# A change to a kernel

A Trainium2 kernel in Tile. Each change is traced through the code before it is run; then its result is given, and at the end why.

## The inputs

The reference program's inputs, by name, type and shape:

~~~text
L0_attn_x: float32 [1, 2048, 512]
L0_attn_w_qkv: float32 [1536, 512]
L0_attn_b_qkv: float32 [1536]
L0_attn_w_out: float32 [512, 512]
L0_attn_b_out: float32 [512]
L0_ffn_gate_W_packed: int32 [4096, 256]
L0_ffn_gate_scales: float32 [4096, 16]
L0_ffn_up_W_packed: int32 [4096, 256]
L0_ffn_up_scales: float32 [4096, 16]
L0_ffn_down_W_packed: int32 [512, 2048]
L0_ffn_down_scales: float32 [512, 128]
~~~

## The kernel

This version passes the check below. Parts that the changes do not touch are left out, as marked.

~~~python
import itertools
import math
from contextlib import ExitStack
import concourse.bass as bass
import concourse.tile as tile
from concourse import mybir
from concourse.masks import make_identity
from concourse._compat import with_exitstack
F32 = mybir.dt.float32
F16 = mybir.dt.float16
BF16 = mybir.dt.bfloat16
U32 = mybir.dt.uint32
I32 = mybir.dt.int32
AF = mybir.ActivationFunctionType
ALU = mybir.AluOpType
AX = mybir.AxisListType
P = 128
S = 2048
D = 512
H = 16
HD = 32
NT = S // P
NB = S // 512
NG = 8
NPAIR = H // 2
# ... lines 26 to 31 stand in the diff
    nc = tc.nc
    PSUM = bass.MemoryType.PSUM
    const = ctx.enter_context(tc.tile_pool(name="const", bufs=1))
    res = ctx.enter_context(tc.tile_pool(name="res", bufs=1))
    small = ctx.enter_context(tc.tile_pool(name="small", bufs=2))
    store = ctx.enter_context(tc.tile_pool(name="store", bufs=1, space=bass.MemoryType.DRAM))
    ps_one = ctx.enter_context(tc.tile_pool(name="ps_one", bufs=7, space=PSUM))
    ps_acc = ctx.enter_context(tc.tile_pool(name="ps_acc", bufs=1, space=PSUM))
    wts = ctx.enter_context(tc.tile_pool(name="wts", bufs=2))
    def weights(nm):
        return wts.tile([P, 7 * 512], F32, tag="w", name=nm)
    xquad = [res.tile([P, 4, D], F32, tag=f"xq{t}", name=f"xq{t}") for t in range(NT // 4)]
    xpair = [xquad[t // 2][:, 2 * (t % 2) : 2 * (t % 2) + 2, :] for t in range(NT // 2)]
    xs = [xpair[t // 2][:, t % 2, :] for t in range(NT)]
    def load_x(tb):
        for t in range(4 * tb, 4 * tb + 4):
# ... lines 48 to 57 left out
    class Norm:
        def __init__(
            self, phase, tb, t_out, temp, on_act=(0, 1, 2, 3), on_pool=(), moments_on_act=False, power=False
        ):
            nm = f"{phase}_{tb}"
            tiles = [xs[4 * tb + i] for i in range(4)]
# ... lines 64 to 66 left out
            if moments_on_act:
                total, square = column("total"), column("square")
                def sums():
                    for i in range(4):
                        nc.scalar.activation(temp(f"sum_{nm}_{i}"), tiles[i], AF.Identity, accum_out=total[:, i : i + 1])
                    nc.scalar.activation(total, total, AF.Identity, scale=-1.0 / D)
                def squares():
                    for i in range(4):
                        nc.scalar.activation(
                            temp(f"sq_{nm}_{i}"), tiles[i], AF.Square, bias=total[:, i : i + 1],
# ... lines 77 to 86 left out
            def scales():
                if power:
                    if moments_on_act:
                        nc.gpsimd.tensor_scalar(rstd, square, 1.0 / D, EPS, ALU.mult, ALU.add)
# ... lines 91 to 93 left out
                    if moments_on_act:
# ... lines 95 to 98 left out
                else:
                    nc.scalar.activation(rstd, mv[:, :, 1], AF.Sqrt, bias=eps)
# ... lines 101 to 104 left out
            xn = [None] * 4
            def normalize(i):
                xn[i] = temp(f"xn_{nm}_{i}")
                if i in on_act:
                    nc.scalar.activation(xn[i], tiles[i], AF.Identity, bias=nbias[:, i : i + 1], scale=rstd[:, i : i + 1])
                else:
                    eng = nc.gpsimd if i in on_pool else nc.vector
                    eng.tensor_scalar(xn[i], tiles[i], mv[:, i, 0:1], rstd[:, i : i + 1], ALU.subtract, ALU.mult)
            def transpose(i):
                xnv = xn[i].rearrange("t (jc p b) -> t jc b p", jc=2, b=2)
                pt = ps_one.tile([P, 4, P], F32, tag="one", name=f"pt_{nm}_{i}")
                for k in range(4):
                    nc.tensor.transpose(pt[:, k, :], xnv[:, k // 2, k % 2, :], ident)
                nc.scalar.copy(t_out[:, :, i * P : (i + 1) * P], pt)
# ... lines 119 to 123 left out
        def steps(self):
            first, second = self.moments
            def rest():
                second()
                self.scales()
            return [first, rest] + self.tiles()
# ... lines 130 to 132 left out
    def x_transposed(phase, tb):
        return res.tile([P, 4, 512], F32, tag=f"xT{tb}", name=f"xT_{phase}_{tb}")
    kept, kept_sums = {}, {}
    def ffn(phase, finish, behind, loads, ready=(), first_w=None):
        with tc.tile_pool(name=f"w{phase}", bufs=1) as wp, tc.tile_pool(name=f"dq{phase}", bufs=1) as dq, tc.tile_pool(
            name=f"act{phase}", bufs=1
        ) as ap:
            def load_codes(m, g, h):
                nm = f"{phase}_{m}_{g}_{h}"
                pk = dq.tile([P, 512], I32, tag="pk", name=f"pk_{nm}", bufs=2)
                sc = dq.tile([P, 512], F32, tag="sc", name=f"sc_{nm}", bufs=2)
                if m < 2:
                    cols = slice(256 * h, 256 * h + 256)
                    nc.sync.dma_start(out=pk.rearrange("p (c n) -> p c n", c=2), in_=packed[m][g][:, :, cols])
                    for c in range(2):
                        nc.sync.dma_start(
                            out=sc[:, bass.ts(c, 256)],
# ... lines 150 to 179 left out
            class Rows:
# ... lines 181 to 189 left out
                def steps(self, m):
                    w = self.w[:, m]
                    a11, a21, a12, a22, s3, s2, s4 = [w[:, i] for i in range(7)]
                    eng = nc.gpsimd
                    return dequant_steps(
                        m, self.g, self.h, *self.codes[m],
                        lambda b: w[:, :4, b, :],
                    ) + [
                        lambda: eng.tensor_tensor(s3, a11, a21, ALU.subtract),
                        lambda: eng.tensor_tensor(s2, a22, s3, ALU.subtract),
                        lambda: eng.tensor_tensor(a21, a21, a22, ALU.add),
                        lambda: eng.tensor_tensor(s4, a12, s2, ALU.subtract),
                    ]
                def keep(self):
                    keep((self.g, self.h), self.flat)
                def inner_sums(self):
                    key = self.g, self.h
                    kept_sums[key] = store.tile([P, 4, 7, P], F32, tag=f"kept_sums_{key}", name=f"kept_sums_{key}")
                    steps = []
# ... lines 209 to 227 left out
            xT, xsum = {}, {}
            def token_sums(tp):
                eng = nc.vector
# ... lines 231 to 234 left out
                t3, t2, t4 = [t[:, i] for i in range(3)]
# ... lines 236 to 241 left out
            def token_factors(tp):
                b1, b2, t = xT[2 * tp], xT[2 * tp + 1], xsum[tp]
                b11, b21, t1, b22 = b1[:, 0:2, :], b1[:, 2:4, :], b2[:, 0:2, :], b2[:, 2:4, :]
                t3, t2, t4 = [t[:, i] for i in range(3)]
# ... lines 246 to 255 left out
            def slot(g, rows, tp, sums, fill, rate, groups=()):
# ... lines 257 to 271 left out
                for m, done in ((0, gelu), (1, gated)):
# ... lines 273 to 277 left out
                    for i in ORDER:
                        ps = ps_one.tile([P, 512], F32, tag="one", name=f"{names[m]}{i}_{nm}")
# ... lines 280 to 313 left out
            def down_pieces(g, tp, wd, inter):
# ... lines 315 to 317 left out
                eng, parts = (nc.gpsimd, 2) if phase == 1 else (nc.vector, 1)
# ... lines 319 to 329 left out
                b11, t1, b21, b22, t3, t2, t4 = [wd[:, i] for i in range(7)]
                b = [None, b11, b21, b22, t4, t1, t2, t3]
                u = {}
                def piece(i, q):
                    nm = f"{phase}_{g}_{tp}_{q}"
                    ps = ps_one.tile([P, 2, 256], F32, tag="one", name=f"po{i}_{nm}")
                    for j in range(2):
                        for k in range(2):
                            nc.tensor.matmul(
                                ps[:, j, :], lhsT=a[i][:, k, bass.ts(2 * q + j, P)], rhs=b[i][:, k, :],
                                start=(k == 0), stop=(k == 1),
                            )
                    x1, x2 = xpair[4 * tp + q], xpair[4 * tp + 2 + q]
                    x11, x12, x21, x22 = [x_[:, :, h : h + 256] for x_ in (x1, x2) for h in (0, 256)]
                    def from_bank(dst, other):
                        stt(dst, ps, 0.5, other, ALU.mult, ALU.add)
                    adder = nc.vector if (g, tp, q) == (NG - 1, 1, 1) else nc.gpsimd
                    def add(dst, other):
                        adder.tensor_tensor(dst, dst, other, ALU.add)
                    def done(second, half, x_):
                        if g == NG - 1:
                            finish(8 * tp + 2 * q + 4 * second, half, x_)
                    def copied(key, bufs):
                        u[key, q] = ap.tile([P, 2, 256], F32, tag=f"d{key}", name=f"d{key}_{nm}", bufs=bufs)
                        nc.scalar.mul(u[key, q], ps, 0.5)
                    if i == 1:
                        copied(2, 2)
                    elif i == 2:
                        from_bank(x11, x11)
                        add(x11, u[2, q])
                        done(0, 0, x11)
                    elif i == 4:
                        from_bank(x21, x21)
                    elif i == 6:
                        from_bank(u[2, q], u[2, q])
                    elif i == 5:
                        copied(4, 1)
                        from_bank(x22, x22)
                        add(u[4, q], u[2, q])
                    elif i == 7:
                        from_bank(u[2, q], u[2, q])
                        add(x21, u[2, q])
                        done(1, 0, x21)
                        add(x22, u[2, q])
                        done(1, 1, x22)
                    else:
                        from_bank(u[4, q], u[4, q])
                        add(x12, u[4, q])
                        done(0, 1, x12)
                order = [(i, q) for q in range(2) for i in (1, 2, 4)] + [(i, q) for q in range(2) for i in (6, 5, 7, 3)]
                return sums, [lambda i=i, q=q: piece(i, q) for i, q in order]
            def down_steps(wd, g):
                steps = []
                for c in range(2):
                    steps += dequant_steps(2, g, c, *load_codes(2, g, c), lambda b, c=c: wd[:, 2 * c : 2 * c + 2, b, :])
                b11, b12, b21, b22, t3, t2, t4 = [wd[:, i] for i in range(7)]
                eng = nc.gpsimd
# ... lines 387 to 395 left out
            def normed(nm):
                return ap.tile([P, D], F32, tag="xn", name=nm, bufs=2)
# ... lines 398 to 401 left out
            if phase == 1:
# ... lines 403 to 409 left out
                n1 = Norm(
                    "f1", 1, xT[1], lambda nm: ap.tile([P, D], F32, tag=tags.pop(), name=nm, bufs=2),
# ... lines 412 to 431 left out
            fill = ([], [])
            for g in range(NG):
# ... lines 434 to 457 left out
                fill = down_pieces(g, 0, wd, [first[0], last[0]])
# ... lines 459 to 471 left out
                fill = down_pieces(g, 1, wd, [first[1], last[1]])
# ... lines 473 to 487 left out
    NP = len(problems) // 2
# ... lines 489 to 515 left out
    def second_ffn(finish, ready, slots):
        with tc.tile_pool(name="w2", bufs=1) as wp, tc.tile_pool(name="act2", bufs=1) as ap:
# ... lines 518 to 530 left out
            class Tokens:
# ... lines 532 to 537 left out
                def sums(self, x):
                    t3, t2, t4 = [self.ys[:, x, k, :] for k in range(3)]
# ... lines 540 to 543 left out
                def inner(self, t, eng=nc.vector):
# ... lines 545 to 549 left out
                    t3, t2, t4 = [self.ys[:, 2 * t : 2 * t + n, k, :] for k in range(3)]
# ... lines 551 to 561 left out
                def factors(self, i):
                    x = (None, 0, 1, 3, 6, 2, 5, 4)[i]
                    v = self.operand(x)
                    t1, t2, t3, t4 = self.sums(x)
                    return [None, v[:, 0, :256], v[:, 1, :256], v[:, 1, 256:], t4, t1, t2, t3]
            outs = {}
            def pair(n, tokens, pieces, hooks):
# ... lines 569 to 572 left out
                def bank(k):
                    return ps_one.tile([P, 2, 256], F32, tag="one", name=f"{k}_{nm}")
# ... lines 575 to 590 left out
                step = 0
# ... lines 592 to 627 left out
            def recombine(n):
                sums, gelus, gated = [], [], []
                half = n // NP
                for g, h, i in pair_of(n):
# ... lines 632 to 634 left out
                    def done(row, second, t, g=g, h=h):
                        gelus.append(lambda: nc.scalar.activation(t[:, 0, :], t[:, 0, :], AF.Gelu_apprx_tanh))
                        def gate():
                            key = half, g, h, second
                            if key not in inter:
                                inter[key] = ap.tile(
                                    [P, 2, 512], F32, tag=f"i{h}{second}", name=f"inter_f2_{half}_{g}_{h}_{second}",
                                    bufs=1 if h == second == 1 else 2,
# ... lines 643 to 670 left out
            def down(half, g):
# ... lines 672 to 684 left out
                def piece(i, q):
# ... lines 686 to 692 left out
                    ps = banks[key]
# ... lines 694 to 737 left out
            class Later:
# ... lines 739 to 749 left out
                def scales(self):
                    eng = nc.gpsimd
# ... lines 752 to 760 left out
                def transpose(self, i):
                    xnv = self.x[i].rearrange("t (jc p b) -> t jc b p", jc=2, b=2)
                    pt = ps_one.tile([P, 4, P], F32, tag="one", name=f"pt_later_{i}")
                    for k in range(4):
                        nc.tensor.transpose(pt[:, k, :], xnv[:, k // 2, k % 2, :], ident)
                    nc.scalar.copy(self.tiles[i // 4][:, :, (i % 4) * P : (i % 4 + 1) * P], pt)
# ... lines 767 to 770 left out
            def at(half, n, step, *steps):
                hooks.setdefault((half * NP + n, step), []).extend(steps)
# ... lines 773 to 796 left out
            t3, t2, t4, _ = outer_sums(*ready, nc.vector)
# ... lines 798 to 801 left out
            at(1, 0, 1, t2)
# ... lines 803 to 813 left out
            pieces = []
            for n in range(2 * NP + 1):
                mine = {k: hooks.pop((n, k), []) for k in range(7)}
                sums, gelus, gated = recombine(n - 1) if n else ([], [], [])
                for k, steps in zip((2, 5, 6) if n == NP else (1, 4, 6), (sums, gelus, gated)):
                    mine[k] = steps + mine[k]
                if n == 2 * NP:
                    pieces.pop(0)()
                    for f in sums + gelus:
                        f()
                    for piece in (pieces.pop(0), pieces.pop(1)):
                        piece()
                    for f in gated + down_sums[:2]:
                        f()
                    for piece in (pieces.pop(0), pieces.pop(0)):
                        piece()
                    for f in down_sums[2:]:
                        f()
                    for piece in pieces:
                        piece()
                    break
                if n + 4 < 2 * NP:
                    mine[6].append(call(fetch, slot(n + 4), pair_of(n + 4)))
                due = n % 7
                plan = [[], []]
                if pieces:
                    for k, f in enumerate(down_sums):
                        if due == (1, 1, 2, 3)[k]:
                            mine[(2, 5, 2, 2)[k]].append(f)
                    take = {NP - 1: 2, NP: 3, 2 * NP - 1: 1}.get(n, (1, 1, 2, 2, 2, 2, 4)[due])
                    mid = (take + 1) // 2
                    plan = [pieces[:mid], pieces[mid:take]]
                    del pieces[:take]
                pair(n, tokens, plan if any(plan) else None, mine)
                if n == NP + 6:
                    for q in range(2):
                        residual[q] = res.tile([P, 4, D], F32, tag=f"xq{q}", name=f"xq_second_{q}")
                        nc.sync.dma_start(out=residual[q].rearrange("p t n -> p (t n)"), in_=away[:, q, :])
                if due == 6:
                    assert len(pieces) == {NP - 1: 2, 2 * NP - 1: 3}.get(n, 0)
                    down_sums, new = down(n // NP, n % NP // 7)
                    pieces += new
    def attention(xT, xT_f, wqk_wv, next_w):
        with tc.tile_pool(name="aw", bufs=1) as aw, tc.tile_pool(name="qk", bufs=1) as qkp, tc.tile_pool(
            name="pp", bufs=4
        ) as pp, tc.tile_pool(name="an", bufs=2) as an:
            wqk_sb, wv_sb, bv_sb = qkv_views(wqk_wv)
            wo_bo = weights("wo_bo")
            wo_sb = wo_bo[:, : 4 * D].rearrange("p (u n) -> p u n", u=4)
            bo_sb = wo_bo[:, 4 * D : 5 * D]
            mrow = wo_bo[:, 5 * D :].bitcast(BF16)
# ... lines 865 to 869 left out
            nc.gpsimd.memset(mask_f, 0.0)
            nc.gpsimd.affine_select(
                out=mask_f[:, 3 * P :], in_=mask_f[:, 3 * P :], compare_op=ALU.is_ge, fill=MASKED, base=0,
                pattern=[[-1, P]], channel_multiplier=1,
            )
            mask_k = aw.tile([P, P], F32, tag="mask_k", name="mask_k")
            nc.gpsimd.memset(mask_k, 0.0)
            nc.gpsimd.affine_select(
                out=mask_k, in_=mask_k, compare_op=ALU.is_ge, fill=MASKED, base=0, pattern=[[1, P]], channel_multiplier=-1
            )
            bqk_sb = aw.tile([P, 2, NQ], F32, tag="bqk", name="bqk_sb")
            nc.sync.dma_start(out=bqk_sb, in_=bqk)
            nc.sync.dma_start(out=wo_sb, in_=wo)
# ... lines 883 to 932 stand in the diff
                    nc.tensor.matmul(
                        po, lhsT=attnT[u][:, bass.ts(t, P)], rhs=wo_sb[:, u, :], start=True, stop=True
                    )
                    nc.vector.tensor_tensor(xs[t], po, xs[t], ALU.add)
                return [lambda t=t: piece(t) for t in range(NT)]
            def quadrant(p, a):
                r = 2 * (p % 2) + a
                return slice(HD * r, HD * r + HD)
            later, divisions = [], {}
            def at(steps, piece):
                divisions.setdefault(now + steps, []).append(piece)
            pending, avs = [], [None]
            def run_later(now):
                while later and later[0][0] <= now:
                    later.pop(0)[1]()
            def around(g, whole, diagonal):
                n = len(whole) if g + 1 < NB else len(whole) // 2
                return whole[:n] + diagonal + whole[n:]
            def maxima(p):
                q, k = qT[(p // 2) % 2], kT[(p // 2) % 2]
                for g in range(NB):
                    parts = an.tile([P, 2, 4, g + 1], F32, tag=f"parts{g}", name=f"parts_{p}_{g}")
                    whole = [(i, kb) for i in range(4) for kb in range(g)]
                    steps = around(g, whole, [(i, g) for i in (3, 2, 1, 0)])
                    for i, kb in steps:
                        n = 512 if kb < g else (i + 1) * P
                        ps = [None, None]
                        def matmuls(a):
                            r = quadrant(p, a)
                            ps[a] = ps_one.tile([P, 512], F32, tag="one", name=f"pm_{p}_{g}_{i}_{kb}_{a}")
                            nc.tensor.matmul(
                                ps[a][:, :n], lhsT=q[r, bass.ts(4 * g + i, P)], rhs=k[r, kb * 512 : kb * 512 + n],
                                start=True, stop=True,
                            )
                        def rest(a, now):
                            most, scores = parts[:, a, i, kb : kb + 1], ps[a][:, :n]
                            if kb == g:
                                nc.vector.tensor_tensor_reduce(
                                    scores, scores, mask_f[:, 512 - n :], 1.0, MASKED, ALU.add, ALU.max, accum_out=most
                                )
                            else:
                                nc.vector.tensor_reduce(most, scores, AX.X, ALU.max)
                            if a == 1 and (i, kb) == steps[-1]:
                                finish(now)
# ... lines 977 to 983 stand in the diff
                                nc.gpsimd.tensor_copy(piece, left)
                                if j < 2:
                                    nxt = an.tile([P, 2, 4], F32, tag=f"left{j}", name=f"left{j}_{p}_{g}")
# ... lines 987 to 998 stand in the diff
            attnT = {}
            def attend(p, width):
                if p % 2 == 0:
                    attnT[p // 2] = an.tile([P, S], F32, tag="attnT", name=f"attnT_{p // 2}", bufs=3)
                dst = attnT[p // 2]
                def order(g):
                    return around(g, list(range(4 * g)), list(range(4 * g, 4 * g + 4)))
                def columns(product, operand, off, **kw):
                    for a in range(2):
                        for h in range(2):
                            group = slice(HD * (2 * a + h), HD * (2 * a + h) + HD)
                            if off <= h * P:
                                dst_ = avs[0][group, product, :].rearrange("p (x n) -> p x n", x=2)
                                rhs = operand[:, a, :].rearrange("p (x y n) -> p x y n", x=2, y=2)[:, :, h, :]
                            elif off <= (2 + h) * P:
# ... lines 1014 to 1017 left out
                            lhsT = ones_f if product else kw["v"][:, HD * a : HD * a + HD]
# ... lines 1019 to 1021 left out
                two, summing, summed = [], [], []
                def denominators():
                    for operand, off in summed.pop(0):
                        columns(1, operand, off)
                def values(g, n, off, pt):
                    c = order(g)[n]
                    if n == 0:
                        avs[0] = ps_acc.tile([P, 2, 256], F32, tag="acc", name=f"av_{p}_{g}")
                    columns(0, pt, off, v=vals[:, c, p % 4, :], start=(n == 0))
                    last = n + 1 == len(order(g))
                    if (n > 0 and n % 2 == 0) or last:
                        denominators()
                    if last:
# ... lines 1035 to 1041 stand in the diff
                            for r in range(4):
                                nc.sync.dma_start(out=flat[r : r + 1, :], in_=both[HD * r : HD * r + 1, 1, :])
                            nc.sync.dma_start(out=packs, in_=flat.rearrange("a (j n) -> (a j) n", j=4))
                        def inverse():
                            nc.vector.reciprocal(packs, packs)
                            back = store.tile([4, 256], F32, tag=f"back{g % 2}", name=f"back_{p}_{g}")
                            nc.sync.dma_start(out=back.rearrange("a (j n) -> (a j) n", j=4), in_=packs)
                            for r in range(4):
                                nc.sync.dma_start(out=rc[HD * r : HD * r + HD, :], in_=back[r].partition_broadcast(HD))
                        def chunk(j):
                            n = slice(j // 2 * P, j // 2 * P + P)
                            if j % 2 == 0:
                                nc.vector.reciprocal(rc[:, n], both[:, 1, n])
                            for a in range(2):
                                r = slice(HD * (2 * a + j % 2), HD * (2 * a + j % 2) + HD)
                                nc.gpsimd.tensor_tensor(
                                    dst[quadrant(p, a), bass.ts(4 * g + j, P)], both[r, 0, n], rc[r, n], ALU.mult
                                )
                        def divided(a, h):
                            r = slice(HD * (2 * a + h), HD * (2 * a + h) + HD)
                            to = dst[quadrant(p, a), bass.ts(g, 512)].rearrange("p (x y n) -> p x y n", x=2, y=2)[:, :, h, :]
                            x_, y_ = [v.rearrange("p (x n) -> p x n", x=2) for v in (both[r, 0, :], rc[r, :])]
                            nc.gpsimd.tensor_tensor(to, x_, y_, ALU.mult)
                        if direct:
                            for j in range(4):
                                at(2 + j, lambda j=j: chunk(j))
                        else:
                            at(4, inverse)
                            when = ((9, 10, 11, 12), (12, 13, 14, 15), (9, 10, 11, 12), (10, 10, 11, 11))[g]
                            for k in range(4):
                                at(when[k], lambda k=k: divided(k // 2, k % 2))
                def step(g, n, copied):
                    c = order(g)[n]
# ... lines 1075 to 1090 stand in the diff
                        r = rows_of(a)
                        nc.tensor.matmul(
                            ps[a][:, off:],
                            lhsT=k[r, bass.ts(c, P)],
                            rhs=q[r, g * 512 + off : (g + 1) * 512],
                            start=False, stop=True,
                        )
                    def rest():
                        pt = pp.tile([P, 2, 512], F32, tag="pt", name=f"pt_{p}_{g}_{c}")
# ... lines 1100 to 1115 stand in the diff
                        if plain[1] > off:
                            nc.scalar.activation(own, own, AF.Exp, scale=scale)
                        two.append((pt, off))
                        pending.append(lambda args=(g, n, off, pt): values(*args))
                    def tail():
                        while summing:
                            summing.pop(0)()
                        if n % 2 == 1:
                            (one, off_1), (other, off_2) = two
                            two.clear()
                            if n + 1 == len(order(g)) or off_1 == 2 * P:
# ... lines 1127 to 1133 stand in the diff
                                    for a, eng in enumerate(engines):
                                        eng.tensor_tensor(s[:, a, off_2:], one[:, a, off_2:], other[:, a, off_2:], ALU.add)
                                summed.append([(s, off_1)])
                                if off_2:
                                    summing.append(add)
                                else:
                                    add()
                        if len(pending) > 2:
                            pending.pop(0)()
                    return maxrows, matmuls, rest, tail, c >= 4 * g
                for g in range(NB):
                    for n in range(0, len(order(g)), width):
                        yield [step(g, n + i, i > 0) for i in range(width)]
            now = 0
            def spread(*lists):
                out = [[] for _ in range(NB)]
                for pieces in lists:
                    n = len(pieces) // NB
                    for g in range(NB):
                        out[g] += pieces[n * g : n * g + n]
                return out
            def block_of(n):
                return max(g for g in range(NB) if STARTS[g] <= n)
            def after_step(diagonal, fill):
                nonlocal now
                now += 1
                run_later(now)
                for step in divisions.pop(now, ()):
                    step()
                if diagonal:
# ... lines 1164 to 1200 stand in the diff
                if p == 5:
# ... lines 1202 to 1208 stand in the diff
                    o2, o3 = project_out(2), project_out(3)
                    fills = [o2[:4], o2[4:8], o2[8:12] + o3[:4], []]
                    for i in range(4):
                        extra.setdefault(STARTS[3] + i, []).append(o3[4 + i])
                    for tb in range(2):
                        xT_f.append(x_transposed("f2", tb))
                        norm = Norm(
                            "f2", tb, xT_f[tb], lambda nm: an.tile([P, D], F32, tag="xn", name=nm), (), power=True
                        )
# ... lines 1218 to 1229 stand in the diff
                    for a in range(2):
                        for maxrows, *_ in steps:
                            maxrows(a)
                        if other:
                            other[0](a)
                    for a in range(2):
                        for _, matmuls, *_ in steps:
                            matmuls(a)
                    if other:
                        other[1](0, now)
                    for _, _, rest, _, _ in steps:
                        rest()
                    if other:
                        other[1](1, now)
                    for _, _, _, tail, _ in steps:
                        tail()
                    for *_, diagonal in steps:
                        after_step(diagonal, fill)
                        for step in extra.get(n, ()):
                            step()
                        n += 1
            assert not later
            xT_f += [x_transposed("f2_sums", tb) for tb in (2, 3)]
            t3, t2, _, _ = outer_sums(*xT_f, nc.vector)
            for step in (t3, t2, outer_sums(*xT_f, nc.gpsimd)[3]):
                step()
            while pending:
                pending.pop(0)()
            for when in sorted(divisions):
                for step in divisions[when]:
                    step()
            for step in inner_first(xT_f[0], xT_f[3]):
                step()
            for piece in o2[12:] + o3[8:12]:
                piece()
            for piece in o3[12:]:
                piece()
    xT_a, xT_f, early = [], [], {}
    def norms_behind(temp):
        for tb in range(2):
            xT_a.append(x_transposed("a", tb))
        a, b = [Norm("a", tb, xT_a[tb], temp) for tb in range(2)]
        tiles = staggered(a, b)
        tiles[1].append(b.moments[1])
        tiles[2].append(b.scales)
# ... lines 1275 to 1278 left out
    def qkv_views(t):
        wqk_sb = t[:, : 2 * D].rearrange("p (j k n) -> p j k n", j=2, k=4)
        return wqk_sb, t[:, 2 * D : 6 * D].rearrange("p (k n) -> p k n", k=4), t[:, 6 * D :]
    def load_qkv():
        early["qkv"] = t = weights("wqk_wv")
        wqk_sb, wv_sb, bv_sb = qkv_views(t)
        nc.sync.dma_start(out=wqk_sb, in_=wqk[0])
        nc.sync.dma_start(out=wv_sb, in_=wv)
        nc.sync.dma_start(out=bv_sb, in_=bv.partition_broadcast(P))
# ... lines 1288 to 1293 left out
    def store_out(t, half, x_):
        rows = out[t * P : (t + 2) * P, half * 256 : half * 256 + 256]
# ... lines 1296 to 1309 left out
):
# ... lines 1311 to 1320 left out
    layout = {
        "x": np.asarray(L0_attn_x).reshape(S, D),
# ... lines 1323 to 1326 left out
        "down_codes": np.asarray(L0_ffn_down_W_packed).T.reshape(NG, 2, P, D).transpose(0, 2, 1, 3),
        "down_scales": np.asarray(L0_ffn_down_scales).T.reshape(NG, 2, 8, D),
        "wqk": wqkv[: 2 * D].reshape(2, NQ, P, 2, P, 2).transpose(1, 4, 0, 3, 5, 2).reshape(NQ, P, 2, 4, P),
        "bqk": bqkv[: 2 * D].reshape(2, NQ, P).transpose(2, 0, 1),
        "wv": wqkv[2 * D :].reshape(D, 2, P, 2).transpose(2, 1, 3, 0).reshape(P, 4, D),
        "bv": bqkv[2 * D :],
        "wo": np.asarray(L0_attn_w_out).T.reshape(4, P, D).transpose(1, 0, 2),
# ... lines 1334 to 1341 left out
    out = nc.dram_tensor("out_0", (S, D), F32, kind="ExternalOutput").ap()
# ... lines 1343 to 1351 left out
~~~

## The check

Each version is built for the chip and then run in the instruction-level simulator with its race detector on. The run must end, and the outputs must be finite and agree with the reference within bounds. A version can fail by a data race, a semaphore race, a deadlock, NaN or inf, wrong values, a read of memory that it has not written, or a refusal by the build. The simulator fills memory that was never written with NaN and refuses most reads of bytes that still belong to an earlier tile. Tile gives a tile its slot at its first write; tiles of one tag take their slots in the order in which the code first writes them, while other ready work may be reordered; a deadlock over slots is found when the kernel is built. The race detector takes semaphore waits and drains, with what follows from them, as order. Queue order serves between TensorE's matmuls and transposes, except in the row-tile case below; on another engine it does not order a compute instruction's write after an earlier compute instruction's read, whatever the distance. It also counts as data races, when nothing orders them, two engines on one PSUM bank and 32-partition quadrant, reads included; two matmuls from different row tiles of one tiling mode into one bank and quadrant; and two Pool instructions in which different Q7 cores both read or both write the same 16 partitions, the cores being counted from each operand's start partition. A wait on an engine's compute instruction covers its earlier compute instructions. Most reads of SBUF or PSUM bytes last written under another tensor's name are refused, padding included.

## Change 1, to the kernel above

~~~diff
--- before.py
+++ after.py
@@ -26,6 +26,7 @@
 NQ = H // 4
 EPS = 1e-5
 STARTS = (0, 4, 12, 24)
+DOUBLE = (0, NPAIR - 1)
 MASKED = -1e30
 @with_exitstack
 def macaron_kernel(ctx: ExitStack, tc: tile.TileContext, x, packed, scales, wqk, bqk, wv, bv, wo, bo, out):
@@ -883,50 +884,74 @@
             nc.sync.dma_start(out=bo_sb, in_=bo.partition_broadcast(P))
             qT = [qkp.tile([P, S], F32, tag=f"qT{i}", name=f"qT{i}") for i in range(2)]
             kT = [qkp.tile([P, S], F32, tag=f"kT{i}", name=f"kT{i}") for i in range(2)]
-            split = [qkp.tile([P, 4, 64], BF16, tag=f"split{i}", name=f"split{i}") for i in range(2)]
+            split = [qkp.tile([P, 4, 64], BF16, tag=f"split{i}", name=f"split{i}") for i in range(4)]
             for t in split:
                 nc.gpsimd.memset(t, 0.0)
             dens = [qkp.tile([P, 256], F32, tag=f"den{i}", name=f"den{i}") for i in range(2)]
             vals = qkp.tile([P, NT, NPAIR // 2, 2 * HD], F32, tag="vals", name="vals")
             ones_f = aw.tile([P, HD], F32, tag="ones_f", name="ones_f")
             nc.gpsimd.memset(ones_f, 1.0)
+            copies = [an.tile([P, S], F32, tag="attnT", name=f"copy{i}", bufs=3) for i in range(2)]
+            mcopy = [an.tile([P, D], F32, tag="xn", name=f"mcopy{i}").bitcast(BF16) for i in range(2)]
             def normed(nm):
                 return an.tile([P, D], F32, tag="both", name=nm)
             norms = []
             for tb in (2, 3):
                 xT.append(x_transposed("a", tb))
-                norms += Norm("a", tb, xT[tb], normed).steps()
-            def project_qk(u):
+                norms += Norm("a", tb, xT[tb], normed, moments_on_act=tb == 3, power=tb == 3).steps()
+            def joined(pieces):
+                def whole(units):
+                    for f in units:
+                        f()
+                return [lambda units=units: whole(units) for units in pieces]
+            def project_qk(u, bank=None):
                 w = wqk_sb
                 def piece(tb, j):
-                    ps = ps_one.tile([P, 512], F32, tag="one", name=f"pqk_{u}_{j}_{tb}")
-                    for k in range(4):
-                        nc.tensor.matmul(ps, lhsT=w[:, j, k, :], rhs=xT[tb][:, k, :], start=(k == 0), stop=(k == 3))
-                    bias = bqk_sb[:, j, u : u + 1]
-                    if j == 0 or u == 0:
-                        nc.scalar.activation((qT, kT)[j][u % 2][:, bass.ts(tb, 512)], ps, AF.Identity, bias=bias)
-                    else:
-                        nc.vector.tensor_scalar(kT[u % 2][:, bass.ts(tb, 512)], ps, bias, None, ALU.add)
-                return [lambda tb=tb, j=j: piece(tb, j) for tb in range(NB) for j in range(2)]
-            def project_v(half):
+                    ps = []
+                    def unit(k):
+                        if k == 0:
+                            pool, tag = bank(2 * tb + j) if bank else (ps_one, "one")
+                            ps.append(pool.tile([P, 512], F32, tag=tag, name=f"pqk_{u}_{j}_{tb}"))
+                        nc.tensor.matmul(
+                            ps[0], lhsT=w[:, j, k, :], rhs=xT[tb][:, k, :], start=(k == 0), stop=(k == 3)
+                        )
+                        if k == 3:
+                            bias = bqk_sb[:, j, u : u + 1]
+                            if j == 0 or u < 2:
+                                nc.scalar.activation(
+                                    (qT, kT)[j][u % 2][:, bass.ts(tb, 512)], ps[0], AF.Identity, bias=bias
+                                )
+                            else:
+                                nc.vector.tensor_scalar(kT[u % 2][:, bass.ts(tb, 512)], ps[0], bias, None, ALU.add)
+                    return [lambda k=k: unit(k) for k in range(4)]
+                return [piece(tb, j) for tb in range(NB) for j in range(2)]
+            def project_v(half, bank=None):
                 def piece(t2):
-                    ps = ps_one.tile([P, 2, 256], F32, tag="one", name=f"pv_{half}_{t2}")
-                    for i in range(2):
+                    ps = []
+                    def unit(n):
+                        if n == 0:
+                            pool, tag = bank(t2) if bank else (ps_one, "one")
+                            ps.append(pool.tile([P, 2, 256], F32, tag=tag, name=f"pv_{half}_{t2}"))
+                        i = n // 2
                         t = 2 * t2 + i
-                        for k in range(4):
+                        for k in (2 * (n % 2), 2 * (n % 2) + 1):
                             nc.tensor.matmul(
-                                ps[:, i, :],
+                                ps[0][:, i, :],
                                 lhsT=xT[t // 4][:, k, (t % 4) * P : (t % 4 + 1) * P],
                                 rhs=wv_sb[:, k, bass.ts(half, 256)],
                                 start=(k == 0),
                                 stop=(k == 3),
                             )
-                    for i in range(2):
-                        nc.vector.tensor_tensor(
-                            vals[:, 2 * t2 + i, :, :].rearrange("p h d -> p (h d)"), ps[:, i, :],
-                            bv_sb[:, bass.ts(half, 256)], ALU.add,
-                        )
-                return [lambda t2=t2: piece(t2) for t2 in range(NT // 2)]
+                        if n < 3:
+                            return
+                        both = vals[:, 2 * t2 : 2 * t2 + 2, :, :].rearrange("p t h d -> p t (h d)")
+                        if half == 0:
+                            nc.scalar.copy(both, ps[0])
+                        for i in range(2):
+                            eng, src = (nc.gpsimd, both) if half == 0 else (nc.vector, ps[0])
+                            eng.tensor_tensor(both[:, i, :], src[:, i, :], bv_sb[:, bass.ts(half, 256)], ALU.add)
+                    return [lambda n=n: unit(n) for n in range(4)]
+                return [piece(t2) for t2 in range(NT // 2)]
             def project_out(u):
                 def piece(t):
                     po = ps_one.tile([P, 512], F32, tag="one", name=f"pp_{u}_{t}")
@@ -977,7 +1002,7 @@
                         def finish(now):
                             nmax = an.tile([P, 2, 4], F32, tag="nmax", name=f"nmax_{p}_{g}")
                             nc.vector.tensor_reduce(nmax, parts, AX.X, ALU.max, negate=True)
-                            sp = split[g % 2]
+                            sp = split[g % 2 + 2 * (p == 1)]
                             left = nmax
                             for j in range(3):
                                 piece = sp.rearrange("p i (a c) -> p a i c", c=HD)[:, :, :, j]
@@ -987,12 +1012,15 @@
                                     nc.gpsimd.tensor_tensor(nxt, left, piece, ALU.subtract)
                                     left = nxt
                             def rows(g=g, sp=sp):
-                                halves = (p % 2,) if p + 1 < NPAIR else (0, 1)
+                                halves = (0, 1) if p in DOUBLE else (p % 2,)
                                 h = slice(64 * halves[0], 64 * halves[-1] + 64)
                                 row = ps_one.tile([P, 512], BF16, tag="one", name=f"row_{p}_{g}")
                                 for b in range(4):
                                     for i in halves:
                                         nc.tensor.transpose(row[64 * i : 64 * i + 64, bass.ts(b, P)], sp[:, b, :], identb)
+                                if p == 0:
+                                    nc.scalar.copy(mcopy[g // 2][64:, bass.ts(g % 2, 512)], row[64:, :])
+                                    h = slice(0, 64)
                                 nc.scalar.copy(mrow[h, bass.ts(g, 512)], row[h, :])
                             later.append((now + (6 if g + 1 == NB else 3), rows))
                         yield matmuls, rest, kb == g
@@ -1035,7 +1063,7 @@
                         both = an.tile([P, 2, 256], F32, tag="both", name=f"both_{p}_{g}")
                         nc.scalar.copy(both, avs[0])
                         rc = dens[g % 2]
-                        direct = p == NPAIR - 1
+                        direct = p in DOUBLE
                         if not direct:
                             flat = store.tile([4, 256], F32, tag=f"flat{g % 2}", name=f"flat_{p}_{g}")
                             packs = an.tile([16, 64], F32, tag="packs", name=f"packs_{p}_{g}")
@@ -1075,16 +1103,17 @@
                     off = max(0, c - 4 * g) * P
                     ps = [None, None]
                     i = 0 if copied else (p // 2) % 2
-                    q, k = qT[i], kT[i]
+                    q, k = (qT[i], kT[i]) if p or not copied else copies
                     def rows_of(a):
-                        return slice(HD * a, HD * a + HD) if copied else quadrant(p, a)
+                        return quadrant(p + copied, a)
                     def maxrows(a):
                         r = rows_of(a)
                         ps[a] = ps_one.tile([P, 512], F32, tag="one", name=f"ps_{p}_{g}_{c}_{a}")
+                        m, at_ = (mrow, g) if p or not copied else (mcopy[g // 2], g % 2)
                         nc.tensor.matmul(
                             ps[a][:, off:],
                             lhsT=ones_b[r.start : r.start + 3, :],
-                            rhs=mrow[r.start : r.start + 3, g * 512 + off : (g + 1) * 512],
+                            rhs=m[r.start : r.start + 3, at_ * 512 + off : (at_ + 1) * 512],
                             start=True, stop=False,
                         )
                     def matmuls(a):
@@ -1100,16 +1129,17 @@
                         scale = 1.0 / math.sqrt(HD)
                         plain = [off, off]
                         if c >= 4 * g:
-                            plain[1] = off + P
-                            own = pt[:, 1, off : off + P]
-                            nc.vector.tensor_tensor(
-                                ps[0][:, off : off + P], ps[0][:, off : off + P], mask_k, ALU.add
-                            )
-                            nc.scalar.copy(own, ps[1][:, off : off + P])
-                            nc.gpsimd.affine_select(
-                                out=own, in_=own, compare_op=ALU.is_ge, fill=MASKED, base=0,
-                                pattern=[[1, P]], channel_multiplier=-1,
-                            )
+                            for a in range(2 if p in DOUBLE else 1):
+                                own = ps[a][:, off : off + P]
+                                nc.vector.tensor_tensor(own, own, mask_k, ALU.add)
+                            if p not in DOUBLE:
+                                plain[1] = off + P
+                                own = pt[:, 1, off : off + P]
+                                nc.scalar.copy(own, ps[1][:, off : off + P])
+                                nc.gpsimd.affine_select(
+                                    out=own, in_=own, compare_op=ALU.is_ge, fill=MASKED, base=0,
+                                    pattern=[[1, P]], channel_multiplier=-1,
+                                )
                         for a in range(2):
                             if plain[a] < 512:
                                 nc.scalar.activation(pt[:, a, plain[a] :], ps[a][:, plain[a] :], AF.Exp, scale=scale)
@@ -1127,7 +1157,7 @@
                                 summed.append([(one, off_1), (other, off_2)])
                             else:
                                 s = pp.tile([P, 2, 512], F32, tag="sum", name=f"sum_{p}_{g}_{n}", bufs=2)
-                                engines = (nc.vector if p + 1 == NPAIR else nc.gpsimd, nc.gpsimd)
+                                engines = (nc.vector if p in DOUBLE else nc.gpsimd, nc.gpsimd)
                                 def add():
                                     if off_1 < off_2:
                                         engines[0].tensor_copy(s[:, :, off_1:off_2], one[:, :, off_1:off_2])
@@ -1164,37 +1194,51 @@
                     for _ in range(-(-len(fill[0]) // fill[1])):
                         fill[0].pop(0)()
                     fill[1] -= 1
-            qk, v = project_qk(0), project_v(0)
-            for piece in qk[:4]:
+            begun = []
+            def bank(n):
+                return (ps_acc, "acc") if n % 2 == 0 and not begun else (ps_one, "one")
+            qk, v, following = project_qk(0, bank), project_v(0, bank), project_qk(1, bank)
+            for piece in joined(qk[:2]):
                 piece()
                 for step in norms[:3]:
                     step()
                 del norms[:3]
-            fill = qk[4:6] + v[:2] + qk[6:8] + v[2:]
-            for n, (matmuls, rest, diagonal) in enumerate(maxima(0)):
+            def second_group():
+                nc.sync.dma_start(out=wqk_sb, in_=wqk[1])
+                for src, dst in zip((qT, kT), copies):
+                    nc.sync.dma_start(out=dst[64:, :], in_=src[0][:64, :])
+            units = []
+            for piece in qk[2:6] + v[:2] + qk[6:] + [second_group] + v[2:] + following[:6]:
+                units += piece if isinstance(piece, list) else []
+                if piece is second_group:
+                    units.append(lambda f=units.pop(): (f(), second_group()))
+            for n, pair in enumerate(zip(maxima(0), maxima(1))):
                 for a in range(2):
-                    matmuls(a)
+                    for matmuls, _, _ in pair:
+                        matmuls(a)
                 for a in range(2):
-                    rest(a, now)
+                    for _, rest, _ in pair:
+                        rest(a, now)
                 now += 1
+                for f in units[: 3 if n < 3 else 2]:
+                    f()
+                del units[: 3 if n < 3 else 2]
                 run_later(now)
-                for step in norms[:2]:
+                for step in norms[:3]:
                     step()
-                del norms[:2]
+                del norms[:3]
                 if 12 <= n < 12 + NT:
                     nc.gpsimd.tensor_tensor(xs[n - 12], xs[n - 12], bo_sb, ALU.add)
-                if n >= 4 and (n - STARTS[block_of(n)]) % (block_of(n) + 1) == 0:
-                    fill.pop(0)()
-            assert not fill
+            assert not units
+            begun.append(True)
             plan = {
-                0: lambda: spread(project_qk(1)),
-                2: lambda: spread(project_qk(2)),
+                0: lambda: [[], following[6], following[7], []],
+                2: lambda: spread(joined(project_qk(2))),
                 3: lambda: spread(project_out(0)),
-                4: lambda: spread(project_v(1)[2:] + [lambda: None] * 2, project_qk(3)),
+                4: lambda: spread(joined(project_v(1))[2:] + [lambda: None] * 2, joined(project_qk(3))),
                 5: lambda: spread(project_out(1)),
             }
             refill = {1: 2, 3: 3}
-            nc.sync.dma_start(out=wqk_sb, in_=wqk[1])
             for p in range(NPAIR):
                 if p in refill:
                     nc.sync.dma_start(out=wqk_sb, in_=wqk[refill[p]])
@@ -1202,7 +1246,7 @@
                     next_w()
                 fills = plan[p]() if p in plan else [[] for _ in range(NB)]
                 if p == 4:
-                    for piece in project_v(1)[:2]:
+                    for piece in joined(project_v(1)[:2]):
                         piece()
                 extra = {}
                 if p + 1 == NPAIR:
@@ -1218,12 +1262,12 @@
                         for i, step in enumerate(norm.steps()):
                             after = ((0, 1, 4, 5, 6, 6, 7, 8, 9, 10), (3, 4, 9, 10, 11, 12, 12, 13, 14, 15))[tb][i]
                             extra.setdefault(STARTS[3] + after, []).append(step)
-                ahead = maxima(p + 1) if p + 1 < NPAIR else iter(())
+                ahead = iter(()) if p in DOUBLE else maxima(p + 1)
                 if p + 2 == NPAIR:
                     for t in (qT, kT):
                         nc.sync.dma_start(out=t[0][0:64, :], in_=t[1][64:128, :])
                 n = 0
-                for steps in attend(p, 2 if p + 1 == NPAIR else 1):
+                for steps in attend(p, 2 if p in DOUBLE else 1):
                     if n in STARTS:
                         fill = [fills[STARTS.index(n)], 4]
                     other = next(ahead, None)
~~~

### Trace

1. Hunks in order.
- `DOUBLE = (0, NPAIR - 1)` is (0, 7).
- `split` goes from 2 to 4 tiles (512 B per partition each). `copies` are two [P, 2048] tiles in tag "attnT" (bufs 3). `mcopy` is two [P, 512] F32 tiles in tag "xn", seen as [P, 1024] BF16.
- The tb=3 norm takes `moments_on_act` and `power`.
- `project_qk` and `project_v` return lists of four units and choose bank "acc" or "one". Half 0 of `vals` goes ACT copy, then a Pool add.
- `maxima` gets its own `split` for p=1; `rows` fills both halves for p=0.
- `attend(0)` becomes `direct`, width 2, with `mask_k` on both heads.
- The opening loop zips `maxima(0)` with `maxima(1)`; the plans are re-cut.

2. Unit count. `qk[2:6] + v[:2] + qk[6:] + v[2:] + following[:6]` is 4+2+2+6+6 = 20 pieces, so 80 units. `second_group` is not a list, so it adds none; `units.append(lambda f=units.pop(): ...)` replaces the last unit of `qk[7]`. The loop has 4+8+12+16 = 40 trips and can consume 3·3 + 37·2 = 83. `assert not units` holds.

3. Is xT[2] complete when unit 8 (`qk[4]`, tb=2, k=0) reads it? Units 0-2 run at n=0, 3-5 at n=1, 6-8 at n=2. Norm steps: two pieces before the loop take 3 each, making 6; n=0 and n=1 add 3 each after their units, making 12. The f2 use indexes `after` tuples of ten entries by step, so one norm has at most 10 steps. All tb=2 steps precede unit 8. The tb=3 steps (to 20) end at n=4; `qk[6]` is units 24-27, from n=10. In order.

4. Are q and k blocks ready for the maxima? Block 0 uses `qk[:2]`, done before the loop. Block 1 starts at n=4 and needs units 0-7; nine are done after n=2. Block 2 starts at n=12 and needs units up to 15; 27 are done. Block 3 starts at n=24 and needs `qk[6:]`, units 24-31; 31 is reached by n=13. Each precedes its reader, and Tile then waits on it.

5. `second_group` runs right after the last `qk[7]` unit, whose k==3 branch writes kT[0]'s last columns. So the DMAs of `src[0][:64, :]` read complete rows, and wqk[1] is loaded before any `following` unit. `copies[0]` is q and `copies[1]` is k, from `zip((qT, kT), copies)`. The copied step reads rows `quadrant(0 + 1, a)` = 64-95 and 96-127, exactly `dst[64:, :]`. For p=7 the copied rows are `quadrant(8, a)` = 0 and 32 of qT[0], the previous rows. No unwritten byte is read.

6. Slots of "attnT": first writes go copy0, copy1, attnT_0, attnT_1 (p=2), attnT_2 (p=4), attnT_3 (p=6). attnT_1 and attnT_2 take the copies' slots, last read in p=0; attnT_3 takes attnT_0's, last read by `project_out(0)` at p=3. No waiting cycle. `mcopy` fills both "xn" slots and is dead after p=0; the next printed user of that tag is the f2 norm.

7. Row maxima. For p=0 `halves` is (0, 1), so `row` gets both 64-partition halves; `row[64:]` goes to `mcopy[g // 2][64:, ...]`, `row[0:64]` to `mrow[0:64]`. Inside a half the `(a c)` layout puts head a at 32a+0..2. The copied step reads 64+32a..+3, columns `at_ * 512 + off`: written there under the same tile. p=1 writes `mrow[64:128]` only, which is why copied p=0 cannot use mrow; it selects `mcopy`. The last finish is at now=39, so `rows` waits for 45, attend step 5; block 3 is read from step 24. Then `maxima(2)` overwrites mrow[0:64] only from p=1 on, p=0 having no `ahead`.

8. Can p=0 and p=1 collide in shared tags? `parts{g}`, `nmax` and `left{j}` have two buffers and two live users. `split[g % 2 + 2 * (p == 1)]` separates p=1 (2, 3) from p=0 (0, 1). split[0] is read by `rows` at now=6 and rewritten at n=23. Closures `rest` and `matmuls` read generator variables, but both are called before either generator advances.

9. PSUM. One loop trip first-writes four `pm` banks; a half-done unit holds one more, in "one" or "acc"; `pt` and `row` are evacuated on the spot. Program order never needs more than six of seven "one" slots. The two `ps[0][:, i, :]` groups are sequential in their bank: i=0 ends before i=1 starts, so clearing the has_written bits harms nothing (PSUM, four rules). Row tiles 0, 64, 32 and 96 write separate tiles; a reused slot waits for its reader. `begun` sends `following[6:]` to "one", so "acc" belongs to `avs` alone in attend.

10. The plan for p=0 is `[[], following[6], following[7], []]`: four units over four diagonal steps per block. They finish qT[1] and kT[1] tb=3 before `maxima(2)`, and before the p=1 refill of wqk_sb.

11. Width 2 in p=0: is `pt` (4 buffers) at risk? In block 3 the diagonals are positions 6-9; raw pair (8, 9) is kept until `values(10)`, while rests 12 and 13 want slots. `values(10)` depends on neither rest, only on written tiles, so it can be scheduled while those rests wait. Carry-over: p=0 leaves values 14 and 15; p=1's first two tails run them, with four tiles live at the peak. `divisions` keys lie ahead of `now`, which rises by one per step, so none is skipped.

12. Masking in p=0 and 7. Both `own` are PSUM F32 with SBUF `mask_k`, one PSUM input, legal on Vector. `plain` stays [off, off], so one Exp per head covers everything and the later `plain[1] > off` branch is skipped. The old affine_select and mask_k use the same pattern and multiplier, so values match.

13. Pool cores and `vals`. The half-0 adds start at partition 0 in every operand. `chunk` for p=0 writes quadrants 0 and 32 and reads `both[r]`, `rc[r]` in 32-partition pieces: cores 0 and 1 each time. GpSimd touches no PSUM, since `src` is `both`; the ACT copy reads it. An in-place add follows its copy by a tracked dependency.

14. Norm tb=3: `power` with `moments_on_act` has printed branches; all four normalizes use `nbias` on ACT. How nbias is formed is left out. SBUF grows by 1 KiB; the total cannot be formed.

15. Weighing. No fault was found. The riskiest new access is the copied step's read of `copies` and `mcopy`; the wrapped `(f(), second_group())` and `mcopy[g // 2][64:, ...]` close it. Remaining doubt is SBUF space and the left-out norm lines. The forecast is a pass.

Verdict before the run: it passes the check (chance of passing: 82 in 100).

### Result

The version passed the check. It also gave the right result on a Trainium2 chip.

## Why change 1 passed

A near version deadlocked:

~~~text
DeadlockException: Deadlock detected!
Tile pqk_1_0_3_7109 (needed by I-7110, InstMatmult from kernel.py::915) is waiting for a slot of tag 'acc' of pool 'ps_acc' (bufs=1); all of that tag's slots are held by av_0_1_7055.
If the tiles on a line above must be live at the same time, raise bufs= for their tag or give some of them another tag.
  line 1386, in kernel: with tile.TileContext(nc) as tc:
~~~

From that version to this one:

~~~diff
--- before.py
+++ after.py
@@ -1195,6 +1195,7 @@
                         fill[0].pop(0)()
                     fill[1] -= 1
+            begun = []
             def bank(n):
-                return (ps_acc, "acc") if n % 2 == 0 else (ps_one, "one")
+                return (ps_acc, "acc") if n % 2 == 0 and not begun else (ps_one, "one")
             qk, v, following = project_qk(0, bank), project_v(0, bank), project_qk(1, bank)
             for piece in joined(qk[:2]):
@@ -1230,4 +1231,5 @@
                     nc.gpsimd.tensor_tensor(xs[n - 12], xs[n - 12], bo_sb, ALU.add)
             assert not units
+            begun.append(True)
             plan = {
                 0: lambda: [[], following[6], following[7], []],
~~~

The easiest place to break is the single "acc" slot, because the opening loop now lends it to projection pieces. `bank` gives even `n` to `ps_acc`. In `project_qk` the argument is `2 * tb + j`, so `following[6]` (tb 3, j 0) asks with 6, an even number. The plan `[[], following[6], following[7], []]` runs it on block 1's diagonal steps of p=0. By then `values` has written `avs[0]` for block 1, and that accumulation is still open.

Without `begun`, as in the near version, the message shows `pqk_1_0_3` waiting for tag 'acc' (bufs=1) while `av_0_1` holds it. The likely cycle, from the code: the projection's matmul stands in TensorE order before the remaining `values` matmuls of block 1, and the ACT `scalar.copy` that would free `av_0_1` needs those.

The passing version appends to `begun` after `assert not units`, so both remaining pieces take "one". Every piece that uses "acc" is finished inside the loop or before it. The deciding rule comes from the message and the printed slot rule: a tile's slot is taken at its first write, and a one-slot tag cannot serve a tile needed before its holder's last use.

The trace in hindsight. The forecast was right. Step 9 decided it: `begun` leaves "acc" to `avs` alone in attend, and the near version, which lacks it, deadlocks on that slot; step 15 ranked the reads of `copies` and `mcopy` as riskier. Step 4 is false in "31 is reached by n=13": 9 + 2·11 = 31 units are done after n=13, indices 0 to 30, so unit 31 runs at n=14, still before block 3 at n=24. The other counts hold: 80 units against room for 83, `later` due at 45, and raw pair (8, 9) released by `values(10)`. Step 14 rested on left-out norm lines and an unformed space total; the pass settles both doubts, for the simulator and, by the stated chip result, for the chip.

To carry over. When a change lends an accumulator's one-slot PSUM tag to other work, check that every borrower, including pieces held back for a later phase, is first written and evacuated before the accumulator opens, is first written after the accumulator is evacuated, or takes another tag.
